# A change to a kernel

A Trainium2 kernel in raw Bass. Each change is traced through the code before it is run; then its result is given, and at the end why.

## The inputs

From the reference program:

~~~python
kernel_name = 'mk_gps_d2_gnn_r16_e8e491'
~~~

The reference program's inputs, by name, type and shape:

~~~text
x: float32 [625, 512]
src: int32 [10000]
dst: int32 [10000]
edge_type_2: int32 [10000]
L0_gnn_basis1: float32 [30, 512, 512]
L0_gnn_att1: float32 [2, 30]
L0_gnn_gate_w1: float32 [2, 512, 1]
L0_gnn_root1: float32 [512, 512]
L0_gnn_bias1: float32 [512]
L0_gnn_basis2: float32 [30, 512, 512]
L0_gnn_att2: float32 [2, 30]
L0_gnn_gate_w2: float32 [2, 512, 1]
L0_gnn_root2: float32 [512, 512]
L0_gnn_bias2: float32 [512]
L0_mix_kqv_w: float32 [512, 1536]
L0_mix_kqv_b: float32 [1536]
L0_mix_proj_w: float32 [512, 512]
L0_mix_proj_b: float32 [512]
L0_mix_n1_g: float32 [512]
L0_mix_n1_b: float32 [512]
L0_mix_n2_g: float32 [512]
L0_mix_n2_b: float32 [512]
L0_mix_mlp_w1: float32 [512, 512]
L0_mix_mlp_b1: float32 [512]
L0_mix_mlp_w2: float32 [512, 512]
L0_mix_mlp_b2: float32 [512]
L0_mix_w: float32 [256, 512]
L0_ffn_router_w: float32 [64, 512]
L0_ffn_w1: float32 [128, 512]
L0_ffn_b1: float32 [128]
L0_ffn_w2: float32 [512, 128]
L0_ffn_b2: float32 [512]
L1_gnn_norm1_g: float32 [512]
L1_gnn_norm1_b: float32 [512]
L1_gnn_norm2_g: float32 [512]
L1_gnn_norm2_b: float32 [512]
L1_gnn_W_conv: float32 [512, 512]
L1_gnn_b_conv: float32 [512]
L1_gnn_Wq: float32 [512, 512]
L1_gnn_Wk: float32 [512, 512]
L1_gnn_Wv: float32 [512, 512]
L1_gnn_Wo: float32 [512, 512]
L1_gnn_proj: float32 [256, 64]
L1_mix_w_qkv: float32 [1536, 512]
L1_mix_w_proj: float32 [512, 512]
L1_mix_b_proj: float32 [512]
L1_ffn_Wg: float32 [512, 8]
L1_ffn_bg: float32 [8]
L1_ffn_W1: float32 [8, 512, 2048]
L1_ffn_b1: float32 [8, 2048]
L1_ffn_W2: float32 [8, 2048, 512]
L1_ffn_b2: float32 [8, 512]
~~~

## The kernel

This version passes the check below. Parts that the changes do not touch are left out, as marked.

~~~python
import concourse.bass as bass
from concourse import mybir
from contextlib import ExitStack
N = 625
H = 512
NE = 10000
P = 125
TT = N // P
KT = H // 128
ET = NE // P
EU = 4
EG = ET // EU
NB = 30
M = 256
E0 = 64
CAP = 512
F0 = 128
E1, F1 = 8, 2048
HEADS, DH = 8, 64
NA = 128
HALF = ((0, 312), (312, 313))
Y0 = 8
ROW = TT * H
COLW = 626
SLOT = 2624
COLS = [("n1_g", 4), ("n1_b", 4), ("kq_b", 8), ("n2_g", 4), ("n2_b", 4), ("mlp_b1", 4), ("bias1", 4),
        ("ffn_b1", 1), ("b_conv", 4), ("g1", 4), ("b1n", 4), ("g2", 4), ("b2n", 4), ("b_proj", 4)]
COL_AT, _at = {}, 0
for _n, _c in COLS:
    COL_AT[_n] = _at
    _at += _c
NCOLS = _at
ROWS = {"v_b": 0, "proj_b": 1, "mlp_b2": 2, "bias2": 3, "ffn_b2": 4}
PSUM_ORDER = [("xnT", 5), ("hT", 5), ("rng", 1), ("A", 20),
# ... lines 35 to 47 left out
ACT_READS = [("xnT", 5), ("hT", 5), ("A", 20), ("kq", 16), ("v", 5), ("xdk", 1), ("wk", 5), ("xdq", 1), ("wq", 5),
# ... lines 49 to 53 left out
READ0, _at = {}, 0
for _n, _c in ACT_READS:
    READ0[_n] = _at
    _at += _c
def gps_two_layers(nc, I, out):
    f32, f16, i32, f32r = mybir.dt.float32, mybir.dt.float16, mybir.dt.int32, mybir.dt.float32r
    ALU, ACT, AX = mybir.AluOpType, mybir.ActivationFunctionType, mybir.AxisListType
    ctx = ExitStack()
    with ctx:
        def sb(name, shape, dt=f32):
            return ctx.enter_context(nc.sbuf_tensor(name, shape, dt))
        sems = {}
        def S(name):
            if name not in sems:
                sems[name] = ctx.enter_context(nc.semaphore(name))
            return sems[name]
        slot = [None] * 8
        slot[0], slot[7] = sb("slot0", [128, SLOT]), sb("slot7", [128, SLOT])
        bank = [ctx.enter_context(nc.psum_tensor(f"bank{i}", [128, 512], f32)) for i in range(8)]
# ... lines 73 to 79 left out
        gate_w = sb("gate_w", [128, 2, KT, 2])
# ... lines 81 to 85 left out
        gates = sb("gates", [P, 2, TT, 2])
        edges = sb("edges", [P, 3, ET], i32)
        small = sb("small", [128, 1024])
        rng_i = sb("rng_i", [1, 16], i32)
        el_i = sb("el_i", [1, 16], i32)
        with ExitStack() as before:
            def sb_before(name, shape, dt=f32):
                return before.enter_context(nc.sbuf_tensor(name, shape, dt))
            for i in range(1, 7):
                slot[i] = sb_before(f"slot{i}", [128, SLOT])
            AT = sb_before("AT", [P, 2, TT, N])
            weights = sb_before("weights", [128, 20736])
        sb("_slot1", [128, SLOT])
        half = {}
        for i in range(2, 7):
            half[i] = sb(f"half{i}", [128, KT, COLW], f32r)
            sb(f"_rest_of_slot{i}", [128, SLOT - KT * COLW])
        xe_hi, xe_lo = half[3], half[4]
        hid_hi, hid_lo = (sb(name, [128, 4, COLW], f32r) for name in ("hid_hi", "hid_lo"))
        sb("_rest_of_AT", [128, 2 * TT * N - 8 * COLW])
        sb("_raw_chunks", [128, 4096])
        ew_hi, ew_lo = (sb(name, [128, 4, 2048], f32r) for name in ("ew_hi", "ew_lo"))
        sb("_rest_of_weights", [128, 20736 - 4096 - 16384])
        def row(s):
            return slot[s][0:P, 0:ROW].rearrange("p (j n) -> p j n", j=TT)
        def col(s):
            return slot[s][:, 0:KT * COLW].rearrange("p (k t) -> p k t", k=KT)
        def wmat(at, k=KT, n=H):
            return weights[:, at:at + k * n].rearrange("p (k n) -> p k n", k=k)
        def rowvec(name):
            return slot[7][0:P, ROWS[name] * H:(ROWS[name] + 1) * H]
        def colvec(name, k):
            return cols[:, COL_AT[name] + k:COL_AT[name] + k + 1]
        x, xn, xnT = row(0), row(1), col(2)
        basis = [wmat(2048 * u) for u in range(2)]
        wrel = [[wmat(4096 + 2048 * (2 * l + r)) for r in range(2)] for l in range(2)]
        kqv_w = wmat(12288, KT, 3 * H)
        proj_w, mlp_w1, mlp_w2 = wmat(12288), wmat(14336), wmat(16384)
        root = [wmat(12288), wmat(14336)]
        prm_w = wmat(18432, KT, M)
        ffn_rt, ffn_w1, ffn_w2 = wmat(19456, KT, E0), wmat(19712, KT, F0), weights[:, 20224:20736]
# ... lines 127 to 139 left out
        gez = tmp[0:P, 1, 0:TT * ET].rearrange("p (j t) -> p j t", j=TT)
        rg = small[0:1, 640:960]
        AT0 = AT[:, 0, :, :].rearrange("p j s -> p (j s)")
        AT1 = AT[:, 1, :, :].rearrange("p j s -> p (j s)")
        An = AT[:, 1, :, :]
        LIN = {"q": 0, "k": 1, "v": 2, "proj": 3}
        LIN_ORDER = ["q", "v", "k", "proj"]
        agg_hi, agg_lo = half[5], half[3]
        conv_hi, conv_lo = (t[:, b, :].rearrange("p (k n) -> p k n", k=KT) for t, b in ((ew_hi, 3), (ew_lo, 1)))
        Z_hi, Z_lo = (half[6], half[2]), (half[5], half[3])
        wrel_hi = [ew_hi[:, b, :] for b in (0, 1)]
        wrel_lo = [ew_lo[:, b, :] for b in (0, 2)]
        wrel_raw = [weights[:, 4096 + 2048 * (2 + r):4096 + 2048 * (3 + r)] for r in range(2)]
        def lin(t, name):
            return t[:, LIN[name], :].rearrange("p (k n) -> p k n", k=KT)
        def wait_split(eng, it, c):
            if c == 1:
                eng.wait_ge(S("ew_split1"), it + 1)
            else:
                eng.wait_ge(S("ew_split"), 7 * it + max(c, 1))
        def raw1(c):
            return wmat(2048 * (c % 2), KT, 256)
        def raw2(c):
            return wmat(2048 * (c % 2) + 1024, 2, H)
        def w1_half(t, f):
            return t[:, f // 2 % 4, 0:1024].rearrange("p (k f) -> p k f", k=KT)[:, :, 128 * (f % 2):128 * (f % 2) + 128]
        def w2_half(t, f):
            return t[:, f // 2 % 4, 1024 + H * (f % 2):1024 + H * (f % 2) + H]
# ... lines 168 to 197 left out
        HEAD_ORDER = [0, 2, 1, 3, 4, 6, 5, 7]
        def ub(stage, h):
            at = HEAD_ORDER.index(h)
            return B(stage, at // 2)[:, M * (at % 2):M * (at % 2) + M]
        def table(s, i, e):
            return slot[s][0:P, TT * e * i:TT * e * (i + 1)].rearrange("p (j e) -> p j e", j=TT)
        rtp, eexp = table(6, 1, E0), small[0:P, 40:45]
        iota_e = sb("iota_e", [128, E0])
        def B(stage, n=0):
            return bank[(TILE0[stage] + n) % 8]
# ... lines 208 to 221 left out
        def xq_tile(n):
            return ("xqa", n) if n < 4 else ("xqb", n - 4)
        def filled(stage, count):
            return TILE0[stage] + count
        def claim(pe, stage, n=0):
            g = TILE0[stage] + n
            if g >= 8:
                name, value = freed[g - 8]
                if name in READ0:
                    pe.wait_ge(S("act_read"), READ0[name] + value)
                else:
                    pe.wait_ge(S(name if name.endswith("_low") else name + "_out"), value)
            return B(stage, n)
        block = ctx.enter_context(nc.Block())
        @block.sync
        def _(sp):
            def load(dst, src, name):
                sp.dma_start(dst, src).then_inc(S(name), 16)
            load(x, I["x"].rearrange("(j p) n -> p j n", p=P), "x_in")
            load(edges[:, :, :], I["edges"], "edges_in")
            load(att[:, :, :, :], I["att"].partition_broadcast(128), "att_in")
            for l in range(2):
                b = I[f"L0_gnn_basis{l + 1}"].rearrange("b (k p) n -> b p k n", p=128)
                done = S(f"w{l}_sum")
                for u in range(2):
                    if l == 1:
                        sp.wait_ge(S("w0_sum"), 4 * 14 + 2 * u + 2)
                    load(basis[u], b[u], f"basis_in{u}")
                with sp.Fori(1, NB // 2) as p:
                    for u in range(2):
                        sp.wait_ge(done, 4 * p + (2 * u - 2))
                        sp.dma_start(basis[u], b[bass.ds(2 * p + u, 1)].rearrange("o p k n -> (o p) k n")).then_inc(S(f"basis_in{u}"), 16)
            sp.wait_ge(S("w1_sum"), 4 * 15)
            load(Wq, I["L1_gnn_Wq"].rearrange("(k p) n -> p k n", p=128), "Wqkvo_in")
            load(Wk, I["L1_gnn_Wk"].rearrange("(k p) n -> p k n", p=128), "Wqkvo_in")
            sp.wait_ge(S("psum_full"), filled("o2", 5))
            load(Wv, I["L1_gnn_Wv"].rearrange("(k p) n -> p k n", p=128), "Wqkvo_in")
            load(Wo, I["L1_gnn_Wo"].rearrange("(k p) n -> p k n", p=128), "Wqkvo_in")
            load(W_conv, I["L1_gnn_W_conv"].rearrange("(k p) n -> p k n", p=128), "Wconv_in")
            load(projT[0:64, :], I["projT"], "projT_in")
            load(projT[64:128, :], I["projT"], "projT_in")
            load(small[0:P, 0:E1], I["L1_ffn_bg"].partition_broadcast(P), "Wg_in")
            load(eb1[:, :], I["eb1"], "eb_in")
            sp.wait_ge(S("psum_full"), filled("fy", 5))
            load(Wg, I["L1_ffn_Wg"].rearrange("(k p) n -> p k n", p=128), "Wg_in")
            sp.wait_ge(S("psum_full"), filled("ak", 1))
            w_lin = [I["w_projT"] if name == "proj" else I["w_qkvT"][:, H * LIN[name]:H * LIN[name] + H] for name in LIN_ORDER]
            for i in range(4):
                if i >= 2:
                    sp.wait_ge(S("lin_split"), i - 1)
                load(wmat(2048 * (i % 2)), w_lin[i].rearrange("(k p) n -> p k n", p=128), f"lin_in{i % 2}")
            sp.wait_ge(S("psum_full"), filled("ha", 1))
            load(eb2, I["L1_ffn_b2"], "eb_in")
            sp.wait_ge(S("elist"), 1)
            sp.wait_ge(S("lin_split"), 4)
            n_act = sp.value_load(el_i[0:1, 8:9], min_val=2, max_val=E1)
            w1v = I["L1_ffn_W1"].rearrange("e (k p) f -> e p k f", p=128)
            w2v = I["L1_ffn_W2"].rearrange("e (f p) n -> e p f n", p=128)
            def load_chunk(e, c):
                w1c, w2c = raw1(c), raw2(c)
                sp.dma_start(w1c, w1v[bass.ds(e, 1), :, :, 256 * c:256 * c + 256].rearrange("o p k f -> (o p) k f")).then_inc(S(f"ew_in{c % 2}"), 16)
                sp.dma_start(w2c, w2v[bass.ds(e, 1), :, 2 * c:2 * c + 2, :].rearrange("o p f n -> (o p) f n")).then_inc(S(f"ew_in{c % 2}"), 16)
            e = sp.value_load(el_i[0:1, 0:1], min_val=0, max_val=E1 - 1)
            for c in range(8):
                if c >= 2:
                    wait_split(sp, 0, c - 2)
                load_chunk(e, c)
            with sp.Fori(0, n_act - 1) as it:
# ... lines 290 to 298 left out
        def _(pool):
            step = [0]
            def link(ins):
                step[0] += 1
                ins.then_inc(S("pool_step"), 1)
                pool.wait_ge(S("pool_step"), step[0])
# ... lines 305 to 321 left out
            pool.iota(iota_dst, pattern=[[1024, 2], [1, P]], base=0, channel_multiplier=0,
                      allow_small_or_imprecise_dtypes=True).then_inc(S("consts"), 1)
            pool.wait_ge(S("rows_in"), 16 * len(ROWS))
            for j in range(TT):
                pool.wait_ge(S("act_read"), READ0["v"] + j + 1)
                pool.tensor_tensor(row(3)[:, j, :], row(3)[:, j, :], rowvec("v_b"), ALU.add).then_inc(S("vrow"), 1)
            for s, name in ((4, "sqk"), (5, "sqq")):
                pool.wait_ge(S(name), 1)
                link(pool.tensor_tensor(col(s)[:, 0:2, 0:N], col(s)[:, 0:2, 0:N], col(s)[:, 2:4, 0:N], ALU.add))
                pool.tensor_tensor(col(s)[:, 0, 0:N], col(s)[:, 0, 0:N], col(s)[:, 1, 0:N], ALU.add).then_inc(S(name + "_sum"), 1)
            pool.wait_ge(S("vrow"), 5)
            pool.wait_ge(S("psum_full"), filled("kptv", 2))
# ... lines 334 to 341 left out
            for j in range(TT):
                link(pool.tensor_tensor(x[:, j, :], x[:, j, :], rowvec("mlp_b2"), ALU.add))
            pool.wait_ge(S("y_row"), 5)
            for j in range(TT):
                pool.tensor_tensor(x[:, j, :], x[:, j, :], row(4)[:, j, :], ALU.add).then_inc(S("x_y"), 1)
            for j in range(TT):
                pool.wait_ge(S("act_read"), READ0["m2"] + j + 1)
                pool.wait_ge(S("x_y"), j + 1)
                pool.tensor_tensor(x[:, j, :], x[:, j, :], row(5)[:, j, :], ALU.add).then_inc(S("x_mix"), 1)
            for n in range(16):
                r, m, (a, w) = n // 8, n // 2 % 4, HALF[n % 2]
                pool.wait_ge(S("Z_full"), n + 1)
                pool.wait_ge(S("act_read"), READ0["Z2"] + n + 1)
                pool.tensor_tensor(Z_lo[r][:, m, a:a + w], col((5, 3)[r])[:, m, a:a + w], Z_hi[r][:, m, a:a + w].bitcast(f32),
                                   ALU.subtract).then_inc(S("Z_low"), 1)
            pool.wait_ge(S("psum_full"), filled("Z2", 16))
            pool.tensor_tensor(AT0, AT0, AT1, ALU.add).then_inc(S("A_sum"), 1)
            for j in range(TT):
                pool.wait_ge(S("act_read"), READ0["fy"] + j + 1)
                pool.tensor_tensor(row(4)[:, j, :], row(4)[:, j, :], rowvec("ffn_b2"), ALU.add).then_inc(S("fy_row"), 1)
            pool.wait_ge(S("act_read"), READ0["ak"] + 1)
            pool.tensor_tensor(sq_ak, akT, akT, ALU.mult).then_inc(S("a_sq"), 1)
            pool.wait_ge(S("act_read"), READ0["aq"] + 1)
            pool.tensor_tensor(sq_aq, aqT, aqT, ALU.mult).then_inc(S("a_sq"), 1)
            pool.wait_ge(S("Wconv_in"), 16)
            pool.tensor_copy(conv_hi, W_conv).then_inc(S("conv_high"), 1)
            pool.wait_ge(S("conv_high"), 1)
            pool.tensor_tensor(conv_lo, W_conv, conv_hi.bitcast(f32), ALU.subtract).then_inc(S("conv_split"), 1)
            def split_linear(i, used):
                hi, lo = (t[:, LIN[LIN_ORDER[i]], :] for t in (ew_hi, ew_lo))
                raw = weights[:, 2048 * (i % 2):2048 * (i % 2) + 2048]
                pool.wait_ge(S(f"lin_in{i % 2}"), 16 * (i // 2) + 16)
                pool.wait_ge(S("psum_full"), used)
                pool.tensor_copy(hi, raw).then_inc(S("lin_high"), 1)
                pool.wait_ge(S("lin_high"), i + 1)
                pool.tensor_tensor(lo, raw, hi.bitcast(f32), ALU.subtract).then_inc(S("lin_split"), 1)
            split_linear(0, filled("av", 1))
            pool.wait_ge(S("kmax"), 1)
# ... lines 380 to 388 left out
            with pool.Fori(0, n_act) as it:
                for c in (0, 2, 3, 4, 5, 6, 7):
                    pool.wait_ge(S("ew_high"), 8 * it + c + 1)
                    pool.tensor_tensor(ew_lo[:, c % 4, :], weights[:, 2048 * (c % 2):2048 * (c % 2) + 2048],
                                       ew_hi[:, c % 4, :].bitcast(f32), ALU.subtract).then_inc(S("ew_split"), 1)
        @block.scalar
        def _(act):
            def load(dst, src, name):
                act.dma_start(dst, src).then_inc(S(name), 16)
            step = [0]
            def link(ins):
                step[0] += 1
                ins.then_inc(S("act_step"), 1)
                act.wait_ge(S("act_step"), step[0])
            def sqrt_for(n, e):
                act.wait_ge(S("ln_var"), n + 1)
                act.activation(sd[:, :] if e == 2 else sd[0:P, :], mv[0:P, :, 1:2].rearrange("p j o -> p (j o)"), ACT.Sqrt,
                               bias=eps[0:P, e:e + 1]).then_inc(S("ln_std"), 1)
            def copy_out(stage, n, dst, src, func=ACT.Copy, **kw):
                act.wait_ge(S("psum_full"), filled(stage, n + 1))
                act.activation(dst, src, func, **kw).then_inc(S("act_read"), 1)
            def transposed(stage, dst):
                for j in range(TT):
                    copy_out(stage, j, dst[:, :, P * j:P * j + P], B(stage, j)[:, 0:KT * P].rearrange("p (k t) -> p k t", k=KT))
            load(cols[:, :], I["cols"], "cols_in")
            load(kqv_w, I["L0_mix_kqv_w"].rearrange("(k p) n -> p k n", p=128), "kqv_in")
            load(prm_w, I["prm_wT"].rearrange("(k p) n -> p k n", p=128), "prm_in")
            load(gate_w[:, :, :, :], I["gate_w"], "gate_in")
            for name in ROWS:
                load(rowvec(name), I["row_" + name].partition_broadcast(P), "rows_in")
            load(ffn_rt, I["router_wT"].rearrange("(k p) n -> p k n", p=128), "ffn_in")
            load(ffn_w1, I["ffn_w1T"].rearrange("(k p) n -> p k n", p=128), "ffn_in")
            load(ffn_w2, I["ffn_w2T"], "ffn_in")
            act.wait_ge(S("consts"), 1)
            sqrt_for(0, 0)
            sqrt_for(1, 1)
            transposed("xnT", xnT)
            act.wait_ge(S("cols_in"), 16)
            for j in range(TT):
                act.wait_ge(S("psum_full"), filled("hT", j + 1))
                for k in range(KT):
                    ins = act.activation(col(4)[:, k, P * j:P * j + P], B("hT", j)[:, P * k:P * k + P], ACT.Identity,
# ... lines 431 to 446 left out
            def exps(w, xd, dst, xdv):
                copy_out(xd, 0, xdv, B(xd)[0:P, 0:TT])
                act.wait_ge(S("act_read"), READ0[xd] + 1)
                for j in range(TT):
                    act.wait_ge(S("psum_full"), filled(w, j // 2 + 1))
                    act.activation(dst[:, j, :], B(w, j // 2)[0:P, M * (j % 2):M * (j % 2) + M], ACT.Exp,
                                   bias=xdv[:, j:j + 1]).then_inc(S("act_read"), 1)
            exps("wk", "xdk", kp, xdk)
            act.wait_ge(S("sqk"), 1)
# ... lines 456 to 483 left out
            act.wait_ge(S("y_row"), 5)
            act.wait_ge(S("psum_full"), filled("h2T", 5))
            act.wait_ge(S("x_y"), 5)
            for j in range(TT):
                for r in range(2):
                    act.activation(row(3 + r)[:, j, :], xn[:, j, :], ACT.Copy, scale=gates[:, 0, j, r:r + 1]).then_inc(S("xg1"), 1)
            for j in range(TT):
                copy_out("m2", j, row(5)[:, j, :], B("m2", j)[0:P, :])
            act.wait_ge(S("x_mix"), 5)
            for l, (Z, last) in enumerate((("Z1", "h1T"), ("Z2", "o2"))):
                if l == 1:
                    for n in range(8):
                        m, (a, w) = n // 2, HALF[n % 2]
                        copy_out("h1T", n, col(1)[:, m, a:a + w], B("h1T", n)[:, 0:w], ACT.Relu, bias=colvec("bias1", m))
                    copy_out("gate2", 0, gates[:, 1, :, :], B("gate2")[0:P, 0:2 * TT].rearrange("p (j r) -> p j r", r=2), ACT.Sigmoid)
                    act.wait_ge(S("act_read"), READ0["gate2"] + 1)
                    for j in range(TT):
                        act.wait_ge(S("psum_full"), filled("h1r", j + 1))
                        for r in range(2):
                            ins = act.activation(row(3 + r)[:, j, :], B("h1r", j)[0:P, :], ACT.Copy, scale=gates[:, 1, j, r:r + 1])
                        ins.then_inc(S("act_read"), 1)
                for n in range(16):
                    r, m, (a, w) = n // 8, n // 2 % 4, HALF[n % 2]
                    if l == 0:
                        copy_out(Z, n, col(5 + r)[:, m, a:a + w], B(Z, n)[:, 0:w])
                        continue
                    act.wait_ge(S("psum_full"), filled(Z, n + 1))
                    act.activation(col((5, 3)[r])[:, m, a:a + w], B(Z, n)[:, 0:w], ACT.Copy).then_inc(S("Z_full"), 1)
                    act.activation(Z_hi[r][:, m, a:a + w], B(Z, n)[:, 0:w], ACT.Copy).then_inc(S("act_read"), 1)
            act.wait_ge(S("psum_full"), filled("h1T", 8))
            act.wait_ge(S("w1_sum"), 4 * 15)
            for r in range(2):
                act.activation(wrel_hi[r], wrel_raw[r], ACT.Copy).then_inc(S("wrel_high"), 1)
            for n in range(7):
                w = min(4, 25 - 4 * n) * P
                copy_out("AnT", n, AT1[:, 500 * n:500 * n + w], B("AnT", n)[0:P, 0:w])
            sqrt_for(3, 0)
            transposed("xfT", col(2))
            act.wait_ge(S("rt_sub"), 1)
            act.activation(rtp, rtp, ACT.Exp).then_inc(S("rt_exp"), 1)
            for n in range(2):
                a, w = HALF[n]
# ... lines 526 to 530 left out
            SC = float(DH) ** -0.25
            copy_out("aq", 0, aqT, B("aq")[:, :].rearrange("p (k t) -> p k t", k=KT), ACT.Copy, scale=SC)
            act.wait_ge(S("bn_var"), 1)
            act.activation(sd[:, 0:KT], mv[:, 0:KT, 1:2].rearrange("p j o -> p (j o)"), ACT.Sqrt, bias=eps[:, 0:1]).then_inc(S("bn_std"), 1)
            copy_out("ak", 0, akT, B("ak")[:, :].rearrange("p (k t) -> p k t", k=KT), ACT.Copy, scale=SC)
            for k in range(KT):
                act.wait_ge(S("bn1"), k + 1)
                act.activation(col(3)[:, k, 0:N], col(3)[:, k, 0:N], ACT.Identity, bias=colvec("b1n", k)).then_inc(S("xbT"), 1)
            copy_out("av", 0, v_aug[:, :, 0:DH], B("av")[:, :].rearrange("p (h d) -> p h d", h=HEADS))
            for j in range(TT):
# ... lines 541 to 546 left out
            for h in HEAD_ORDER:
                act.activation(ke[:, h, :], ub("uk", h), ACT.Exp, bias=abias_k[:, h:h + 1]).then_inc(S("act_read"), 1)
            for n in range(8):
                m, (a, w) = n // 2, HALF[n % 2]
# ... lines 551 to 560 left out
            def phi_exp(n0, n1):
                for n in range(n0, n1):
                    act.wait_ge(S("xmin"), n + 1)
                    w = HALF[n % 2][1] if n < 8 else H
                    t = tmp[:, n % 2, 0:w] if n < 8 else tmp[0:P, n % 2, 0:w]
                    act.activation(t, t, ACT.Exp).then_inc(S("xexp"), 1)
# ... lines 567 to 589 left out
            def split_chunk(it, c):
                act.wait_ge(S(f"ew_in{c % 2}"), 128 * it + 32 * (c // 2) + 32)
                act.wait_ge(S("y_mm"), 16 * it + 2 * c - 6 + Y0)
                act.activation(ew_hi[:, c % 4, :], weights[:, 2048 * (c % 2):2048 * (c % 2) + 2048], ACT.Copy).then_inc(S("ew_high"), 1)
# ... lines 594 to 612 left out
        def _(dve):
            step = [0]
            def link(ins):
                step[0] += 1
                ins.then_inc(S("dve_step"), 1)
                dve.wait_ge(S("dve_step"), step[0])
# ... lines 619 to 650 left out
            def bc(v, e):
                return v.unsqueeze(2).to_broadcast([P, TT, e])
            def iota_bc(e):
                return iota_e[0:P, 0:e].unsqueeze(1).to_broadcast([P, TT, e])
            def top_two(val, e, tables, best, low):
                eq, hot = tables[0], tables[1:3]
                idx = small[0:P, 20:25]
                for i in range(2):
                    link(dve.tensor_reduce(best[i], val, AX.X, ALU.max))
                    link(dve.tensor_tensor(eq, val, bc(best[i], e), ALU.is_equal))
                    link(dve.scalar_tensor_tensor(eq, eq, -float(e), iota_bc(e), ALU.mult, ALU.add))
                    link(dve.tensor_reduce(idx, eq, AX.X, ALU.min))
                    link(dve.tensor_tensor(hot[i], eq, bc(idx, e), ALU.is_equal))
                    if i == 0:
                        link(dve.scalar_tensor_tensor(tables[3], hot[0], -low, val, ALU.mult, ALU.add))
                        val = tables[3]
# ... lines 667 to 713 left out
            def sum_bases(l, p0, p1):
                done = S(f"w{l}_sum")
                if p0 == 0:
                    if l == 0:
                        dve.wait_ge(S("att_in"), 16)
                    for u in range(2):
                        dve.wait_ge(S(f"basis_in{u}"), 16 * (15 * l + 1))
                        for r in range(2):
                            if u == 0:
                                dve.tensor_scalar(wrel[l][r], basis[u], att[:, l, r, 0:1], None, ALU.mult).then_inc(done, 1)
                            else:
                                dve.wait_ge(done, r + 1)
                                dve.scalar_tensor_tensor(wrel[l][r], basis[u], att[:, l, r, 1:2], wrel[l][r],
                                                         ALU.mult, ALU.add).then_inc(done, 1)
                    p0 = 1
                with dve.Fori(p0, p1) as p:
                    for u in range(2):
                        dve.wait_ge(S(f"basis_in{u}"), 16 * p + 16 * (15 * l + 1))
                        for r in range(2):
                            dve.wait_ge(done, 4 * p + (2 * u + r - 1))
                            dve.scalar_tensor_tensor(wrel[l][r], basis[u], att[:, l, r, bass.ds(2 * p + u, 1)], wrel[l][r],
                                                     ALU.mult, ALU.add).then_inc(done, 1)
            dve.wait_ge(S("psum_full"), filled("A", 20))
            sum_bases(0, 0, 9)
            dve.wait_ge(S("psum_full"), filled("D", 1))
            dve.tensor_scalar(rD, B("D")[0:P, 0:TT], 256e-8, None, ALU.add).then_inc(S("D_out"), 1)
            dve.wait_ge(S("D_out"), 1)
            dve.reciprocal(rD, rD).then_inc(S("rD"), 1)
            sum_bases(0, 9, 10)
            layernorm(row(4), row(3), "yn_row", wait="y_row")
            sum_bases(0, 10, 15)
            sum_bases(1, 0, 15)
            for r in range(2):
                dve.wait_ge(S("wrel_high"), r + 1)
                dve.tensor_tensor(wrel_lo[r], wrel_raw[r], wrel_hi[r].bitcast(f32), ALU.subtract).then_inc(S("wrel_low"), 1)
            dve.wait_ge(S("A_sum"), 1)
            deg = small[0:P, 982:987]
            link(dve.tensor_reduce(deg, AT[:, 0, :, :], AX.X, ALU.add))
            link(dve.tensor_scalar(deg, deg, 1.0, None, ALU.max))
            link(dve.reciprocal(deg, deg))
            for j in range(TT):
                dve.tensor_scalar(AT[:, 0, j, :], AT[:, 0, j, :], deg[:, j:j + 1], None, ALU.mult).then_inc(S("A_mean"), 1)
            for j in range(TT):
                dve.wait_ge(S("psum_full"), filled("o2", j + 1))
                dve.wait_ge(S("x_mix"), j + 1)
                dve.tensor_tensor(x[:, j, :], B("o2", j)[0:P, :], x[:, j, :], ALU.add).then_inc(S("o2_out"), 1)
            layernorm(x, row(1), "xf_row", wait="o2_out")
            dve.wait_ge(S("psum_full"), filled("rt", 1))
            T = [table(6, i, E0) for i in range(8)]
# ... lines 763 to 766 left out
            link(dve.tensor_reduce(b1, T[0], AX.X, ALU.max))
            dve.tensor_tensor(T[1], T[0], bc(b1, E0), ALU.subtract).then_inc(S("rt_sub"), 1)
            dve.wait_ge(S("rt_exp"), 1)
            link(dve.tensor_reduce(s1, T[1], AX.X, ALU.add))
# ... lines 771 to 830 left out
            def phi_tile(n):
                if n < 8:
                    a, w = HALF[n % 2]
                    return B(*xq_tile(n))[:, 0:w], tmp[:, n % 2, 0:w], col(3)[:, n // 2, a:a + w]
                return B("xk", n - 8)[0:P, :], tmp[0:P, n % 2, :], row(4)[:, n - 8, :]
            def phi_min(n):
                name, at = xq_tile(n) if n < 8 else ("xk", n - 8)
                dve.wait_ge(S("psum_full"), filled(name, at + 1))
                if n >= 2:
                    dve.wait_ge(S("xq_out" if n - 2 < 8 else "xk_out"), n - 1 if n - 2 < 8 else n - 9)
                src, t, _ = phi_tile(n)
                dve.tensor_scalar(t, src, 0.0, None, ALU.min).then_inc(S("xmin"), 1)
            def phi(n0, n1):
                phi_min(n0)
                for n in range(n0, n1):
                    if n + 1 < n1:
                        phi_min(n + 1)
                    dve.wait_ge(S("xexp"), n + 1)
                    src, t, dst = phi_tile(n)
                    dve.scalar_tensor_tensor(dst, src, 0.0, t, ALU.max, ALU.add).then_inc(S("xq_out" if n < 8 else "xk_out"), 1)
# ... lines 851 to 863 left out
            SCALE = float(DH) ** -0.5
# ... lines 865 to 886 left out
            U = [table(6, i, E1) for i in range(6)]
# ... lines 888 to 941 left out
        def _(pe):
            def group(out, pairs):
                for i, (a, b) in enumerate(pairs):
                    ins = pe.matmul(out, a, b, start=i == 0, stop=i == len(pairs) - 1)
                return ins
            def to_cols(stage, src, ready, n=TT, free=P):
                for j in range(n):
                    bk = claim(pe, stage, j)
                    pe.wait_ge(S(ready), j + 1)
                    for k in range(KT):
                        ins = pe.transpose(bk[:, P * k:P * k + P], src[:, j, 128 * k:128 * k + 128], ident[0:P, 0:P])
                    ins.then_inc(S("psum_full"), 1)
            def to_rows(stage, src):
                for j in range(TT):
                    bk = claim(pe, stage, j)
                    for k in range(KT):
                        ins = pe.transpose(bk[0:P, 128 * k:128 * k + 128], src[:, k, P * j:P * j + P], ident[:, :])
                    ins.then_inc(S("psum_full"), 1)
            def cols_out(stage, w, at, act_in, tiles=KT, n0=0, k_in=KT, columns=None):
                for m in range(tiles):
                    for hf, (a, wd) in enumerate(HALF):
                        n = n0 + 2 * m + hf
                        bk = claim(pe, stage, n)
                        if columns and m == 0:
                            pe.wait_ge(S("act_read"), READ0[columns] + (3, TT)[hf])
                        group(bk[:, 0:wd], [(w[:, k, at + 128 * m:at + 128 * m + 128], act_in[:, k, a:a + wd])
                                            for k in range(k_in)]).then_inc(S("psum_full"), 1)
            def rows_out(stage, act_in, w, at=0, k_in=KT, width=H):
                for j in range(TT):
                    bk = claim(pe, stage, j)
                    group(bk[0:P, 0:width], [(act_in[:, k, P * j:P * j + P], w[:, k, at:at + width])
                                             for k in range(k_in)]).then_inc(S("psum_full"), 1)
            def split_cols_out(stage, wh, wl, th, tl, tiles=range(8), n0=0):
                for n in tiles:
                    m, (a, w) = n // 2, ((0, 312), (312, 314))[n % 2]
                    bk = claim(pe, stage, n - n0)
                    group(bk[:, 0:w], [(wt[:, k, 128 * m:128 * m + 128], t[:, k, a:a + w]) for k in range(KT)
                                       for wt, t in ((wh, th), (wh, tl), (wl, th))]).then_inc(S("psum_full"), 1)
            def split_rows_out(stage, name):
                wh, wl = lin(ew_hi, name), lin(ew_lo, name)
                for j in range(TT):
                    bk = claim(pe, stage, j)
                    group(bk[0:P, :], [(t[:, k, P * j:P * j + P], wt[:, k, :]) for k in range(KT)
                                       for t, wt in ((hid_hi, wh), (hid_hi, wl), (hid_lo, wh))]).then_inc(S("psum_full"), 1)
            def small_rows(stage, act_in, w, width, columns=None):
                bk = claim(pe, stage)
                for j in range(TT):
                    if columns:
                        pe.wait_ge(S("act_read"), READ0[columns] + j + 1)
                    ins = group(bk[0:P, width * j:width * j + width], [(act_in[:, k, P * j:P * j + P], w[:, k, :]) for k in range(KT)])
                ins.then_inc(S("psum_full"), 1)
# ... lines 993 to 1019 left out
            def features(w, xd, srcT, squares, ready):
                for j in range(TT):
                    if j % 2 == 0:
                        bk = claim(pe, w, j // 2)
                    ins = group(bk[0:P, M * (j % 2):M * (j % 2) + M], [(srcT[:, k, P * j:P * j + P], prm_w[:, k, :]) for k in range(KT)])
                    if j % 2 == 1 or j == TT - 1:
                        ins.then_inc(S("psum_full"), 1)
                bk = claim(pe, xd)
                pe.wait_ge(S(ready), 1)
                for j in range(TT):
                    ins = group(bk[0:P, j:j + 1], [(squares[:, 0, P * j:P * j + P], eps[:, 2:3])])
                ins.then_inc(S("psum_full"), 1)
# ... lines 1032 to 1054 left out
            for c in range(2):
                bk = claim(pe, "pv", c)
                group(bk[:, :], [(vtkp[:, k, 128 * c:128 * c + 128], proj_w[:, k, :]) for k in range(KT)]).then_inc(S("psum_full"), 1)
            bk = claim(pe, "D")
            pe.wait_ge(S("act_read"), READ0["ks"] + 1)
# ... lines 1060 to 1068 left out
            pe.wait_ge(S("mlp1_in"), 16)
            cols_out("m1", mlp_w1, 0, col(5), columns="h2T")
            pe.wait_ge(S("act_read"), READ0["m1"] + 8)
            pe.wait_ge(S("mlp2_in"), 16)
            rows_out("m2", col(6), mlp_w2)
            def neighbours(stage):
                for n in range(16):
                    r, m, (a, w) = n // 8, n // 2 % 4, HALF[n % 2]
                    bk = claim(pe, stage, n)
                    group(bk[:, 0:w], [(row(3 + r)[:, j, 128 * m:128 * m + 128], AT[:, r, j, a:a + w]) for j in range(TT)])\
                        .then_inc(S("psum_full"), 1)
            pe.wait_ge(S("act_read"), READ0["A"] + 20)
            pe.wait_ge(S("xg1"), 10)
            neighbours("Z1")
            pe.wait_ge(S("act_read"), READ0["Z1"] + 16)
            pe.wait_ge(S("root1_in"), 16)
            pe.wait_ge(S("w0_sum"), 60)
            for m in range(KT):
                for hf, (a, w) in enumerate(HALF):
                    bk = claim(pe, "h1T", 2 * m + hf)
                    group(bk[:, 0:w], [(wt[:, k, 128 * m:128 * m + 128], act_in[:, k, a:a + w])
                                       for wt, act_in in ((root[0], xnT), (wrel[0][0], col(5)), (wrel[0][1], col(6)))
                                       for k in range(KT)]).then_inc(S("psum_full"), 1)
            pe.wait_ge(S("act_read"), READ0["h1T"] + 8)
            small_rows("gate2", col(1), gate_w[:, 1, :, :], 2)
            to_rows("h1r", col(1))
            pe.wait_ge(S("act_read"), READ0["h1r"] + 5)
            neighbours("Z2")
            pe.wait_ge(S("root2_in"), 16)
            for j in range(TT):
                bk = claim(pe, "o2", j)
                for k in range(KT):
                    pe.matmul(bk[0:P, :], col(1)[:, k, P * j:P * j + P], root[1][:, k, :], start=k == 0, stop=False)
            pe.wait_ge(S("Z_low"), 16)
            pe.wait_ge(S("wrel_low"), 2)
            for j in range(TT):
                products = [(zt[r][:, k, P * j:P * j + P], wt[r][:, H * k:H * k + H]) for r in range(2) for k in range(KT)
                            for zt, wt in ((Z_hi, wrel_hi), (Z_hi, wrel_lo), (Z_lo, wrel_hi))]
                for i, (a, b) in enumerate(products):
                    ins = pe.matmul(B("o2", j)[0:P, :], a, b, start=False, stop=i == len(products) - 1)
                ins.then_inc(S("psum_full"), 1)
            pe.wait_ge(S("A_mean"), 5)
            for n in range(7):
                bk = claim(pe, "AnT", n)
                for b in range(4 * n, min(4 * n + 4, 25)):
                    i, j = b // TT, b % TT
                    ins = pe.transpose(bk[0:P, P * (b % 4):P * (b % 4) + P], AT[:, 0, j, P * i:P * i + P], ident[0:P, 0:P])
                ins.then_inc(S("psum_full"), 1)
            to_cols("xfT", row(1), "xf_row")
            pe.wait_ge(S("ffn_in"), 48)
            small_rows("rt", col(2), ffn_rt, E0, columns="xfT")
            cols_out("hf", ffn_w1, 0, col(2), tiles=1)
            pe.wait_ge(S("act_read"), READ0["hf"] + 2)
            for j in range(TT):
                bk = claim(pe, "fy", j)
                group(bk[0:P, :], [(hfT[:, P * j:P * j + P], ffn_w2)]).then_inc(S("psum_full"), 1)
            bk = claim(pe, "pos")
            pe.wait_ge(S("chosen"), 1)
# ... lines 1127 to 1155 left out
            def random_features(stage, t):
                for n in range(4):
                    claim(pe, stage, n)
                    for h in HEAD_ORDER[2 * n:2 * n + 2]:
                        o = 64 * (h % 2)
                        ins = group(ub(stage, h), [(t[o:o + 64, h // 2, :], projT[o:o + 64, :])])
                    ins.then_inc(S("psum_full"), 1)
# ... lines 1163 to 1249 left out
                def output(f):
                    pe.wait_ge(S("hid_split"), 16 * it + f + 2)
                    for j in range(TT):
                        hh, hl = (t[:, f % 4, P * j:P * j + P] for t in (hid_hi, hid_lo))
                        products = ((hh, w2_half(ew_hi, f)), (hh, w2_half(ew_lo, f)), (hl, w2_half(ew_hi, f)))
                        for i, (a, b) in enumerate(products):
                            ins = pe.matmul(bank[j][0:P, :], a, b, start=f == 0 and i == 0, stop=f == 15 and i == 2)
                    ins.then_inc(S("y_mm"), 1)
# ... lines 1258 to 1271 left out
_COLS = {"n1_g": "L0_mix_n1_g", "n1_b": "L0_mix_n1_b", "n2_g": "L0_mix_n2_g", "n2_b": "L0_mix_n2_b", "mlp_b1": "L0_mix_mlp_b1",
         "bias1": "L0_gnn_bias1", "ffn_b1": "L0_ffn_b1", "b_conv": "L1_gnn_b_conv", "g1": "L1_gnn_norm1_g", "b1n": "L1_gnn_norm1_b",
         "g2": "L1_gnn_norm2_g", "b2n": "L1_gnn_norm2_b", "b_proj": "L1_mix_b_proj"}
_PLAIN = ["x", "L0_gnn_basis1", "L0_gnn_basis2", "L0_gnn_root1", "L0_gnn_root2", "L0_mix_kqv_w",
          "L0_mix_proj_w", "L0_mix_mlp_w1", "L0_mix_mlp_w2", "L1_gnn_Wq", "L1_gnn_Wk", "L1_gnn_Wv", "L1_gnn_Wo", "L1_gnn_W_conv",
          "L1_ffn_Wg", "L1_ffn_bg", "L1_ffn_W1", "L1_ffn_W2", "L1_ffn_b2"]
def kernel(**inputs):
# ... lines 1279 to 1302 left out
    for name, a in laid.items():
        arrays["in_" + name] = _np.ascontiguousarray(a)
        aps[name] = nc.dram_tensor("in_" + name, a.shape, _mybir.dt.from_np(a.dtype), kind="ExternalInput").ap()
    out = nc.dram_tensor("out_0", (N, H), _mybir.dt.float32, kind="ExternalOutput").ap()
# ... lines 1307 to 1310 left out
~~~

## The check

Each version is built for the chip and then run in the instruction-level simulator with its race detector on. The run must end, and the outputs must be finite and agree with the reference within bounds. A version can fail by a data race, a semaphore race, a deadlock, NaN or inf, wrong values, a read of memory that it has not written, or a refusal by the build. The simulator fills memory that was never written with NaN and refuses most reads of bytes that still belong to an earlier tile. The race detector takes semaphore waits and drains, with what follows from them, as order. Queue order serves between TensorE's matmuls and transposes, except in the row-tile case below; on another engine it does not order a compute instruction's write after an earlier compute instruction's read, whatever the distance. It also counts as data races, when nothing orders them, two engines on one PSUM bank and 32-partition quadrant, reads included; two matmuls from different row tiles of one tiling mode into one bank and quadrant; and two Pool instructions in which different Q7 cores both read or both write the same 16 partitions, the cores being counted from each operand's start partition. A wait on an engine's compute instruction covers its earlier compute instructions. Most reads of SBUF or PSUM bytes last written under another tensor's name are refused, padding included.

## Change 1, to the kernel above

~~~diff
--- before.py
+++ after.py
@@ -20,6 +20,7 @@
 NA = 128
 HALF = ((0, 312), (312, 313))
 Y0 = 8
+EVEN = ((0, 312), (311, 314))
 ROW = TT * H
 COLW = 626
 SLOT = 2624
@@ -95,9 +96,8 @@
                 slot[i] = sb_before(f"slot{i}", [128, SLOT])
             AT = sb_before("AT", [P, 2, TT, N])
             weights = sb_before("weights", [128, 20736])
-        sb("_slot1", [128, SLOT])
         half = {}
-        for i in range(2, 7):
+        for i in range(1, 7):
             half[i] = sb(f"half{i}", [128, KT, COLW], f32r)
             sb(f"_rest_of_slot{i}", [128, SLOT - KT * COLW])
         xe_hi, xe_lo = half[3], half[4]
@@ -146,10 +146,13 @@
         LIN_ORDER = ["q", "v", "k", "proj"]
         agg_hi, agg_lo = half[5], half[3]
         conv_hi, conv_lo = (t[:, b, :].rearrange("p (k n) -> p k n", k=KT) for t, b in ((ew_hi, 3), (ew_lo, 1)))
-        Z_hi, Z_lo = (half[6], half[2]), (half[5], half[3])
-        wrel_hi = [ew_hi[:, b, :] for b in (0, 1)]
-        wrel_lo = [ew_lo[:, b, :] for b in (0, 2)]
-        wrel_raw = [weights[:, 4096 + 2048 * (2 + r):4096 + 2048 * (3 + r)] for r in range(2)]
+        Z_AT = (5, 3)
+        Z_hi, Z_lo = ((half[6], half[1]), (half[6], half[2])), (half[5], half[3])
+        GATED = ((3, 4), (3, 1))
+        wrel_raw = [[weights[:, 4096 + 2048 * (2 * l + r):4096 + 2048 * (2 * l + r + 1)] for r in range(2)] for l in range(2)]
+        wrel_hi = [[ew_lo[:, b, :] for b in (2, 3)], [ew_hi[:, b, :] for b in (0, 1)]]
+        wrel_lo = [[ew_hi[:, b, :] for b in (0, 1)], [ew_lo[:, b, :] for b in (0, 2)]]
+        h1 = col(4)
         def lin(t, name):
             return t[:, LIN[name], :].rearrange("p (k n) -> p k n", k=KT)
         def wait_split(eng, it, c):
@@ -251,6 +254,10 @@
                     for u in range(2):
                         sp.wait_ge(done, 4 * p + (2 * u - 2))
                         sp.dma_start(basis[u], b[bass.ds(2 * p + u, 1)].rearrange("o p k n -> (o p) k n")).then_inc(S(f"basis_in{u}"), 16)
+            sp.wait_ge(S("psum_full"), filled("h1T", 8))
+            load(ffn_rt, I["router_wT"].rearrange("(k p) n -> p k n", p=128), "ffn_in")
+            load(ffn_w1, I["ffn_w1T"].rearrange("(k p) n -> p k n", p=128), "ffn_in")
+            load(ffn_w2, I["ffn_w2T"], "ffn_in")
             sp.wait_ge(S("w1_sum"), 4 * 15)
             load(Wq, I["L1_gnn_Wq"].rearrange("(k p) n -> p k n", p=128), "Wqkvo_in")
             load(Wk, I["L1_gnn_Wk"].rearrange("(k p) n -> p k n", p=128), "Wqkvo_in")
@@ -348,12 +355,16 @@
                 pool.wait_ge(S("act_read"), READ0["m2"] + j + 1)
                 pool.wait_ge(S("x_y"), j + 1)
                 pool.tensor_tensor(x[:, j, :], x[:, j, :], row(5)[:, j, :], ALU.add).then_inc(S("x_mix"), 1)
-            for n in range(16):
-                r, m, (a, w) = n // 8, n // 2 % 4, HALF[n % 2]
-                pool.wait_ge(S("Z_full"), n + 1)
-                pool.wait_ge(S("act_read"), READ0["Z2"] + n + 1)
-                pool.tensor_tensor(Z_lo[r][:, m, a:a + w], col((5, 3)[r])[:, m, a:a + w], Z_hi[r][:, m, a:a + w].bitcast(f32),
-                                   ALU.subtract).then_inc(S("Z_low"), 1)
+            for r in range(2):
+                pool.wait_ge(S("wrel_high"), r + 1)
+                pool.tensor_tensor(wrel_lo[0][r], wrel_raw[0][r], wrel_hi[0][r].bitcast(f32), ALU.subtract).then_inc(S("wrel_low0"), 1)
+            for l, Z in enumerate(("Z1", "Z2")):
+                for n in range(16):
+                    r, m, (a, w) = n // 8, n // 2 % 4, HALF[n % 2]
+                    pool.wait_ge(S("Z_full"), 16 * l + n + 1)
+                    pool.wait_ge(S("act_read"), READ0[Z] + n + 1)
+                    pool.tensor_tensor(Z_lo[r][:, m, a:a + w], col(Z_AT[r])[:, m, a:a + w], Z_hi[l][r][:, m, a:a + w].bitcast(f32),
+                                       ALU.subtract).then_inc(S("Z_low"), 1)
             pool.wait_ge(S("psum_full"), filled("Z2", 16))
             pool.tensor_tensor(AT0, AT0, AT1, ALU.add).then_inc(S("A_sum"), 1)
             for j in range(TT):
@@ -416,9 +427,6 @@
             load(gate_w[:, :, :, :], I["gate_w"], "gate_in")
             for name in ROWS:
                 load(rowvec(name), I["row_" + name].partition_broadcast(P), "rows_in")
-            load(ffn_rt, I["router_wT"].rearrange("(k p) n -> p k n", p=128), "ffn_in")
-            load(ffn_w1, I["ffn_w1T"].rearrange("(k p) n -> p k n", p=128), "ffn_in")
-            load(ffn_w2, I["ffn_w2T"], "ffn_in")
             act.wait_ge(S("consts"), 1)
             sqrt_for(0, 0)
             sqrt_for(1, 1)
@@ -490,30 +498,31 @@
             for j in range(TT):
                 copy_out("m2", j, row(5)[:, j, :], B("m2", j)[0:P, :])
             act.wait_ge(S("x_mix"), 5)
-            for l, (Z, last) in enumerate((("Z1", "h1T"), ("Z2", "o2"))):
+            def high_weights(l):
+                act.wait_ge(S("psum_full"), filled("m2", 5) if l == 0 else filled("h1T", 8))
+                act.wait_ge(S(f"w{l}_sum"), 4 * 15)
+                for r in range(2):
+                    act.activation(wrel_hi[l][r], wrel_raw[l][r], ACT.Copy).then_inc(S("wrel_high"), 1)
+            high_weights(0)
+            for l, Z in enumerate(("Z1", "Z2")):
                 if l == 1:
                     for n in range(8):
                         m, (a, w) = n // 2, HALF[n % 2]
-                        copy_out("h1T", n, col(1)[:, m, a:a + w], B("h1T", n)[:, 0:w], ACT.Relu, bias=colvec("bias1", m))
+                        skip = a - EVEN[n % 2][0]
+                        copy_out("h1T", n, h1[:, m, a:a + w], B("h1T", n)[:, skip:skip + w], ACT.Relu, bias=colvec("bias1", m))
                     copy_out("gate2", 0, gates[:, 1, :, :], B("gate2")[0:P, 0:2 * TT].rearrange("p (j r) -> p j r", r=2), ACT.Sigmoid)
                     act.wait_ge(S("act_read"), READ0["gate2"] + 1)
                     for j in range(TT):
                         act.wait_ge(S("psum_full"), filled("h1r", j + 1))
                         for r in range(2):
-                            ins = act.activation(row(3 + r)[:, j, :], B("h1r", j)[0:P, :], ACT.Copy, scale=gates[:, 1, j, r:r + 1])
+                            ins = act.activation(row(GATED[1][r])[:, j, :], B("h1r", j)[0:P, :], ACT.Copy, scale=gates[:, 1, j, r:r + 1])
                         ins.then_inc(S("act_read"), 1)
                 for n in range(16):
                     r, m, (a, w) = n // 8, n // 2 % 4, HALF[n % 2]
-                    if l == 0:
-                        copy_out(Z, n, col(5 + r)[:, m, a:a + w], B(Z, n)[:, 0:w])
-                        continue
                     act.wait_ge(S("psum_full"), filled(Z, n + 1))
-                    act.activation(col((5, 3)[r])[:, m, a:a + w], B(Z, n)[:, 0:w], ACT.Copy).then_inc(S("Z_full"), 1)
-                    act.activation(Z_hi[r][:, m, a:a + w], B(Z, n)[:, 0:w], ACT.Copy).then_inc(S("act_read"), 1)
-            act.wait_ge(S("psum_full"), filled("h1T", 8))
-            act.wait_ge(S("w1_sum"), 4 * 15)
-            for r in range(2):
-                act.activation(wrel_hi[r], wrel_raw[r], ACT.Copy).then_inc(S("wrel_high"), 1)
+                    act.activation(col(Z_AT[r])[:, m, a:a + w], B(Z, n)[:, 0:w], ACT.Copy).then_inc(S("Z_full"), 1)
+                    act.activation(Z_hi[l][r][:, m, a:a + w], B(Z, n)[:, 0:w], ACT.Copy).then_inc(S("act_read"), 1)
+            high_weights(1)
             for n in range(7):
                 w = min(4, 25 - 4 * n) * P
                 copy_out("AnT", n, AT1[:, 500 * n:500 * n + w], B("AnT", n)[0:P, 0:w])
@@ -744,8 +753,8 @@
             sum_bases(0, 10, 15)
             sum_bases(1, 0, 15)
             for r in range(2):
-                dve.wait_ge(S("wrel_high"), r + 1)
-                dve.tensor_tensor(wrel_lo[r], wrel_raw[r], wrel_hi[r].bitcast(f32), ALU.subtract).then_inc(S("wrel_low"), 1)
+                dve.wait_ge(S("wrel_high"), 2 + r + 1)
+                dve.tensor_tensor(wrel_lo[1][r], wrel_raw[1][r], wrel_hi[1][r].bitcast(f32), ALU.subtract).then_inc(S("wrel_low1"), 1)
             dve.wait_ge(S("A_sum"), 1)
             deg = small[0:P, 982:987]
             link(dve.tensor_reduce(deg, AT[:, 0, :, :], AX.X, ALU.add))
@@ -1075,35 +1084,41 @@
                 for n in range(16):
                     r, m, (a, w) = n // 8, n // 2 % 4, HALF[n % 2]
                     bk = claim(pe, stage, n)
-                    group(bk[:, 0:w], [(row(3 + r)[:, j, 128 * m:128 * m + 128], AT[:, r, j, a:a + w]) for j in range(TT)])\
+                    group(bk[:, 0:w], [(row(GATED[stage == "Z2"][r])[:, j, 128 * m:128 * m + 128], AT[:, r, j, a:a + w]) for j in range(TT)])\
                         .then_inc(S("psum_full"), 1)
             pe.wait_ge(S("act_read"), READ0["A"] + 20)
             pe.wait_ge(S("xg1"), 10)
             neighbours("Z1")
-            pe.wait_ge(S("act_read"), READ0["Z1"] + 16)
             pe.wait_ge(S("root1_in"), 16)
-            pe.wait_ge(S("w0_sum"), 60)
-            for m in range(KT):
-                for hf, (a, w) in enumerate(HALF):
-                    bk = claim(pe, "h1T", 2 * m + hf)
-                    group(bk[:, 0:w], [(wt[:, k, 128 * m:128 * m + 128], act_in[:, k, a:a + w])
-                                       for wt, act_in in ((root[0], xnT), (wrel[0][0], col(5)), (wrel[0][1], col(6)))
-                                       for k in range(KT)]).then_inc(S("psum_full"), 1)
+            for n in range(8):
+                m, (a, w) = n // 2, EVEN[n % 2]
+                bk = claim(pe, "h1T", n)
+                for k in range(KT):
+                    pe.matmul(bk[:, 0:w], root[0][:, k, 128 * m:128 * m + 128], xnT[:, k, a:a + w], start=k == 0, stop=False)
+            pe.wait_ge(S("Z_low"), 16)
+            pe.wait_ge(S("wrel_low0"), 2)
+            for n in range(8):
+                m, (a, w) = n // 2, EVEN[n % 2]
+                products = [(wt[r][:, H * k + 128 * m:H * k + 128 * m + 128], zt[r][:, k, a:a + w]) for r in range(2) for k in range(KT)
+                            for wt, zt in ((wrel_hi[0], Z_hi[0]), (wrel_hi[0], Z_lo), (wrel_lo[0], Z_hi[0]))]
+                for i, (wk, zk) in enumerate(products):
+                    ins = pe.matmul(B("h1T", n)[:, 0:w], wk, zk, start=False, stop=i == len(products) - 1)
+                ins.then_inc(S("psum_full"), 1)
             pe.wait_ge(S("act_read"), READ0["h1T"] + 8)
-            small_rows("gate2", col(1), gate_w[:, 1, :, :], 2)
-            to_rows("h1r", col(1))
+            small_rows("gate2", h1, gate_w[:, 1, :, :], 2)
+            to_rows("h1r", h1)
             pe.wait_ge(S("act_read"), READ0["h1r"] + 5)
             neighbours("Z2")
             pe.wait_ge(S("root2_in"), 16)
             for j in range(TT):
                 bk = claim(pe, "o2", j)
                 for k in range(KT):
-                    pe.matmul(bk[0:P, :], col(1)[:, k, P * j:P * j + P], root[1][:, k, :], start=k == 0, stop=False)
-            pe.wait_ge(S("Z_low"), 16)
-            pe.wait_ge(S("wrel_low"), 2)
+                    pe.matmul(bk[0:P, :], h1[:, k, P * j:P * j + P], root[1][:, k, :], start=k == 0, stop=False)
+            pe.wait_ge(S("Z_low"), 32)
+            pe.wait_ge(S("wrel_low1"), 2)
             for j in range(TT):
                 products = [(zt[r][:, k, P * j:P * j + P], wt[r][:, H * k:H * k + H]) for r in range(2) for k in range(KT)
-                            for zt, wt in ((Z_hi, wrel_hi), (Z_hi, wrel_lo), (Z_lo, wrel_hi))]
+                            for zt, wt in ((Z_hi[1], wrel_hi[1]), (Z_hi[1], wrel_lo[1]), (Z_lo, wrel_hi[1]))]
                 for i, (a, b) in enumerate(products):
                     ins = pe.matmul(B("o2", j)[0:P, :], a, b, start=False, stop=i == len(products) - 1)
                 ins.then_inc(S("psum_full"), 1)
~~~

### Trace

1. The hunks in order.
- `EVEN = ((0, 312), (311, 314))`: a column split with even widths.
- `half` now starts at 1: `half1` (f32r) plus `_rest_of_slot1` replace `_slot1`.
- Names: `Z_AT`, per-layer `Z_hi`, shared `Z_lo`, `GATED`, per-layer `wrel_raw`/`wrel_hi`/`wrel_lo`, `h1 = col(4)`.
- SP: the ffn loads arrive after `filled("h1T", 8)`; the ACT copies of them go.
- Pool: splits layer 0's relation weights, then Z1 and Z2 residues; `Z_full` and `Z_low` count to 32.
- ACT: `high_weights(0)` before Z1, `high_weights(1)` after Z2; Z1 drained like Z2; h1 and gated rows move.
- DVE: waits `wrel_high` 3 and 4, increments `wrel_low1`.
- PE: h1T becomes an fp32 root part left open in 8 banks, then 24 f32r products per tile.

2. Layout. `half1` is 4*626 = 2504 words and its rest 120, so 2624, exactly the old `_slot1`. Later addresses do not move. AT is 6250 words: the two hid tensors take 5008 and the rest 1242. Then in `weights` words `ew_hi` is 4096..12288 and `ew_lo` is 12288..20480.
 Hence `wrel_hi[0]` = 16384..18432 and 18432..20480; `wrel_lo[0]` = 4096..6144 and 6144..8192; `wrel_hi[1]` = 4096..8192; `wrel_lo[1]` = 12288..14336 and 16384..18432.

3. Does `wrel_hi[0]` overwrite something live? It covers mlp_w2 (16384..18432), prm_w (18432..19456), ffn_rt, ffn_w1 and the first 256 words of ffn_w2. mlp_w2 is last read by m2; `act.wait_ge(S("psum_full"), filled("m2", 5) ...)` covers that and PE's earlier prm_w reads. The ffn matrices are loaded afterwards, in full, under `weights`, so their readers do not see `ew_lo` bytes. Three loads give 48, which PE's `ffn_in` wait asks for.
 Does the reload race with readers of `wrel_hi[0][1]`? PE reads it in h1T and Pool before `wrel_low0` reaches 2; PE waits for that before finishing h1T, and SP waits h1T tile 8. Ordered.

4. `wrel_lo[0][r]` is the same memory as `wrel_raw[0][r]` (4096+2048r): an in-place subtract on Pool, same start and stride. ACT's read of raw precedes `wrel_high`, and Pool waits r+1. For r=0 it touches 4096..6144 only, leaving raw for r=1. Raw is complete because ACT waits `w0_sum` 60: 4 adds for the first pair and 56 in the loop. DVE's `sum_bases(1)` writes 8192..12288, disjoint.

5. Layer 1 weights. `high_weights(1)` overwrites `wrel_lo[0]`; it waits h1T tile 8, so PE has read it. `wrel_lo[1][0]` covers root[0], and `wrel_lo[1][1]` covers `wrel_hi[0][0]`; DVE waits `wrel_high` 3 and 4, which follow the same h1T wait. ACT makes increments 1, 2 then 3, 4, so each threshold has one meaning. root[1] at 14336..16384 is not covered by any of them. Its load's lines are left out.

6. Z1 drain. Tile 0: `psum_full`, ACT writes col(5) with `Z_full` 1, then half[6] with `act_read`. Slot 5 held m2 rows read by Pool; ACT waited `x_mix` 5. Slot 6 held m1 columns read by PE for m2; ACT waited m2 in `high_weights(0)`.
 Tile 8: col(3) and half[1]. Slot 3 held gated rows read by Z1 tiles 0..7; `psum_full` for tile 8 covers those. Slot 1 held xn, read by ACT itself in the xg1 loop. Does only queue order protect that write? No: PE waits `xg1` 10 before Z1, and ACT waits PE's tile.
 Tile 15: `Z_full` 16, `act_read` READ0+16; the count of 16 is unchanged.

7. Pool's residue: l=0, n=0 waits `Z_full` 1; n=15 waits 16; l=1, n=0 waits 17; the last waits 32. The `act_read` wait covers the Z_hi write. It reads col(5)/col(3) under the slot name and writes half[5]/half[3] over the same columns; PE then reads only the half names. Columns 0..624 are all written, in pieces of 312 and 313.

8. h1T on PE. n=0 uses columns 0..311; n=1 uses 311..624, 314 wide; n=7 the same with m=3. No read reaches column 625, so padding is not read from xnT or the halves. Is start 311 legal for f32r? The Trainium skill on SBUF asks for a start at a multiple of the element size, which 4*311 is; width 314 fits a 512-word bank. Stationary slices H*k+128*m..+128 end at 2048.
 Column 311 is computed twice, in different banks. ACT's `skip` is 312-311 = 1 for odd n, reading 1..313 into h1 columns 312..624. Correct columns.

9. Accumulation. Each tile has a bank to itself, start only on root k=0, stop on the last of 24 products. The PSUM page of the Trainium skill says a matmul without first_mm adds where the bit is set; nothing else starts in that bank before the group closes. Eight tiles fill eight distinct banks. Claims wait on the Z1 reads; the table's lines are partly left out, but the Z1 count is the same and the second ACT read covers the first.

10. Could the open banks make a cycle? PE holds all eight and waits `Z_low` 16 and `wrel_low0` 2. Those need Pool, which needs ACT's Z1 copies and `wrel_high`, which need Z1 tiles already issued and `w0_sum`. DVE reaches 60 through yn_row and the basis loads, without h1T. SP's h1T wait sits after both basis loops, and `Wq` is later work. No cycle in the printed lines.

11. Second layer. h1 in slot 4: its gated rows were read by Z1, finished before h1T. ACT then writes row(3) and row(1) over half[3] and half[1], whose last PE reads are in h1T. Z2 reads `GATED[True]` = (3, 1), matching. Z2 tile 0 rewrites half[5] and half[6], both finished in h1T; tile 8 writes col(3) after r=0's reads, and half[2] over xnT after the root part. h1 stays in slot 4 until o2, untouched by Z2. PE waits `Z_low` 32 and `wrel_low1` 2. Afterwards layernorm rewrites row(1) after `o2_out`, and fy rewrites row(4) later; both follow o2. The layernorm body is partly left out, but its output row is unchanged.

12. Values: hi*hi + hi*lo + lo*hi replaces the fp32 product, the form o2 already has, so the error should be small. The riskiest access is the reuse of prm_w/ffn space for `wrel_hi[0]`; SP's `filled("h1T", 8)` wait and the full reload close it. The remaining doubt is the odd f32r start at 311 and unseen users of slots 1 and 4. The forecast is a pass.

Verdict before the run: it passes the check (chance of passing: 80 in 100).

### Result

The version passed the check.

## Why change 1 passed

A near version failed with a data race:

~~~text
RaceCondition: Single-core race (core 0)
READ(half5) without proper synchronization with prior op WRITE(half5) which is Pool instruction #73, but this READ is only synchronized with Pool instructions through #72.
Prior Instruction I-554 :  PL TensorTensor wait:S[act_read]>=128 out=[dt.float32r@half5_set:[[2504, 128], [1, 312]]] in=[dt.float32@slot5_set:[[2624, 128], [1, 312]], dt.float32@half6_set:[[2504, 128], [1, 312]]] op=AluOpType.subtract  update:S[Z_low]++1
[cut]
~~~

From that version to this one:

~~~diff
--- before.py
+++ after.py
@@ -1115,5 +1115,5 @@
                 for k in range(KT):
                     pe.matmul(bk[0:P, :], h1[:, k, P * j:P * j + P], root[1][:, k, :], start=k == 0, stop=False)
-            pe.wait_ge(S("Z_low"), 16)
+            pe.wait_ge(S("Z_low"), 32)
             pe.wait_ge(S("wrel_low1"), 2)
             for j in range(TT):
~~~

The easiest place to break is the shared residue pair. Both layers use one `Z_lo`, `(half[5], half[3])`, and one count, `Z_low`. Layer 0 raises the count to 16 and layer 1 raises it from 16 to 32.

`pe.wait_ge(S("Z_low"), 32)` therefore keeps o2 right: only 32 means that Pool has rewritten all sixteen pieces for layer 1.

The near version waited for 16. That was already met by layer 0 before h1T finished, so it held back none of layer 1's subtractions. The message fits. The prior write is a Pool subtract into `half5`, 312 wide, from `slot5` and `half6`, with `update:S[Z_low]++1`. The read is ordered only through Pool #72, while this write is #73. Since the one differing line is this wait, #72 is likely layer 0's last subtract, #73 layer 1's first, and the reader an o2 matmul on `Z_lo`; the cut message does not name the reader.

The rule comes from the code's counting and the message: a wait on a running count must include the earlier layer's increments. In the version before change 1 only layer 1 raised `Z_low`, so 16 was the full count there.

On a chip (not run) the early read could take bytes that Pool has not yet rewritten, or half-written residues.

The trace in hindsight. Steps 7 and 11 decided it: step 7 counts `Z_full` through both layers up to 32, and step 11 has PE waiting `Z_low` 32, the very line whose smaller value raced. Step 11 states that wait without trying the value 16. Recounted, 16 plus 16 increments make 32.

The passing run settles, for the simulator and the build, the doubt about the f32r start at 311 and the one about unseen users of slots 1 and 4. Step 9's claim table, step 5's load of root[1] and step 11's layernorm body rested on left-out lines. Step 12's small error was an estimate; the run confirms it within the check's bounds.

To carry over. When a second pass starts to reuse a buffer and its semaphore without a reset, recount every wait on it: a later consumer's wait on it must include the first pass's increments (for one that reads the whole buffer, the sum of both passes' increments), since the old threshold is met by the first pass alone.
